# A change to a kernel

A Trainium2 kernel in raw Bass. Each change is traced through the code before it is run; then its result is given, and at the end why.

## The inputs

From the reference program:

~~~python
kernel_name = 'mk_flamingo_gated_d1_seqx_r4_84fd6c'
~~~

The reference program's inputs, by name, type and shape:

~~~text
x: float32 [4, 1024, 256]
ctx_768: float32 [4, 77, 192]
g_xattn: float32 [1]
g_ffn: float32 [1]
L0_xattn_ln1_g: float32 [256]
L0_xattn_ln1_b: float32 [256]
L0_xattn_ln2_g: float32 [192]
L0_xattn_ln2_b: float32 [192]
L0_xattn_Wq: float32 [256, 256]
L0_xattn_bq: float32 [256]
L0_xattn_Wk: float32 [192, 256]
L0_xattn_bk: float32 [256]
L0_xattn_Wv: float32 [192, 256]
L0_xattn_bv: float32 [256]
L0_xattn_Wo: float32 [256, 256]
L0_xattn_bo: float32 [256]
L0_ffn_gate_w: float32 [256, 8]
L0_ffn_gate_b: float32 [8]
L0_ffn_w1: float32 [8, 256, 1024]
L0_ffn_b1: float32 [8, 1024]
L0_ffn_w2: float32 [8, 1024, 256]
L0_ffn_b2: float32 [8, 256]
~~~

## The kernel

This version passes the check below. Parts that the changes do not touch are left out, as marked.

~~~python
import concourse.bass as bass
from concourse import mybir
from contextlib import ExitStack
def gated_attention_and_routed_experts(
    nc, x, ctx_768, g_xattn, g_ffn, ln1_g, ln1_b, ln2_g, ln2_b, Wq, bq, Wk, bk, Wv, bv, Wo, bo,
    gate_w, gate_b, w1, b1, w2, b2, out,
):
    F32, F16, I32, U32 = mybir.dt.float32, mybir.dt.float16, mybir.dt.int32, mybir.dt.uint32
    ALU = mybir.AluOpType
    ACT = mybir.ActivationFunctionType
    AX = mybir.AxisListType
    ds = bass.ds
    P = 128
    B, L, D = x.shape
    _, LC, DC = ctx_768.shape
    E, _, H = w1.shape
    KO = 2
    T = L // P
    NT = B * T
    ND = D // P
    NH = H // P
# ... lines 22 to 26 left out
    PS = HT * P
    S = (KO * B * L + E * (PS - 1)) // PS
    SP = HT * S + 2
# ... lines 30 to 35 stand in the diff
    U = 4
    LOOPS = (S - 3) // U
    HC = 512 // PS
    NHB = NH // HC
    assert ND == 2 and NBLK == 2 and B * L == 4096 and LC <= P and NC <= 512
    xrows = nc.dram_tensor("xrows", (B * L + P, XW), F32, kind="Internal").ap()
    sums = nc.dram_tensor("sums", (B * L + P, D), F32, kind="Internal").ap()
    with ExitStack() as ctx:
        def sb(name, shape, dt=F32):
            return ctx.enter_context(nc.sbuf_tensor(name, shape, dt))
        def sem(name):
            return ctx.enter_context(nc.semaphore(name))
        bank = [ctx.enter_context(nc.psum_tensor(f"bank{i}", [P, 512], F32)) for i in range(8)]
        w1h = sb("w1h", [P, E * ND * H], F16)
        w1l = sb("w1l", [P, E * ND * H], F16)
        w2h = sb("w2h", [P, E * NH * D], F16)
        w2l = sb("w2l", [P, E * NH * D], F16)
        RAW = ND * H + NH * D
        pool0 = sb("pool0", [P, 2 * RAW])
        raw = [pool0[:, i * RAW:(i + 1) * RAW] for i in range(2)]
# ... lines 56 to 75 left out
        ones = sb("ones", [P, P])
        ones16 = sb("ones16", [P, P], F16)
        zero16 = sb("zero16", [P, P], F16)
        before16 = sb("before16", [P, P], F16)
        iotaR = sb("iotaR", [P, P], F16)
        iotaJ = sb("iotaJ", [P, E * JE], F16)
        iota_e = sb("iota_e", [P, E])
# ... lines 83 to 93 left out
        tg = sb("tg", [P, 2])
# ... lines 95 to 99 left out
        gbr = sb("gbr", [P, E])
# ... lines 101 to 129 left out
        xb = [sb(f"xb{i}", [P, T, D]) for i in range(1)]
        xext = sb("xext", [P, T, XW])
        xhat = [xext[:, i, 0:D] for i in range(T)]
# ... lines 133 to 139 left out
        mv = sb("mv", [P, T, 2])
        vv = sb("vv", [P, T])
        rs = sb("rs", [P, T])
# ... lines 143 to 146 left out
        lg = sb("lg", [P, T, E])
        lgd = sb("lgd", [P, T, E])
        ex = sb("ex", [P, T, E])
        mx = sb("mx", [P, T, 8])
        ix = sb("ix", [P, T, 8], U32)
        ixf = sb("ixf", [P, KO, T])
        oh = sb("oh", [P, KO, T, E])
        msk = sb("msk", [P, T, E])
        msk16 = sb("msk16", [P, T, E], F16)
        gs = sb("gs", [P, T])
        gr = sb("gr", [P, T])
        ge = sb("ge", [P, T, E])
        macc = sb("macc", [P, E], F16)
        msum = sb("msum", [P, E])
        ohp = sb("ohp", [P, KO * T, E])
        lp = sb("lp", [P, KO * T])
        lpi = sb("lpi", [P, KO * T], I32)
        ri = sb("ri", [P, KO * T], I32)
        ji = sb("ji", [P, KO * T], I32)
        rf = sb("rf", [P, KO * T])
        jf = sb("jf", [P, KO * T])
# ... lines 168 to 175 stand in the diff
        bnd2 = sb("bnd2", [P, 2], I32)
        sclr = sb("sclr", [P, 2])
        scl = sb("scl", [P, 2])
        gg = sb("gg", [P, 1])
        b1raw = sb("b1raw", [P, E * NH])
# ... lines 181 to 204 left out
        s_const = sem("s_const")
        s_zrow = sem("s_zrow")
        s_zst = sem("s_zst")
# ... lines 208 to 215 left out
        s_b1k = sem("s_b1k")
# ... lines 217 to 246 left out
        s_rs = sem("s_rs")
        s_nm = sem("s_nm")
        s_xhat = sem("s_xhat")
# ... lines 250 to 262 left out
        s_xn = sem("s_xn")
        s_t2 = sem("s_t2")
        s_xnT = sem("s_xnT")
        s_lg = sem("s_lg")
        s_lgb = sem("s_lgb")
        s_mx8 = sem("s_mx8")
        s_ix = sem("s_ix")
        s_ixf = sem("s_ixf")
        s_lgd = sem("s_lgd")
        s_ex = sem("s_ex")
        s_oh = sem("s_oh")
        s_msk = sem("s_msk")
        s_m16 = sem("s_m16")
        s_gs = sem("s_gs")
        s_gr = sem("s_gr")
        s_gtg = sem("s_gtg")
# ... lines 279 to 285 stand in the diff
        s_lpi = sem("s_lpi")
        s_ri = sem("s_ri")
        s_ji = sem("s_ji")
        s_rf = sem("s_rf")
        s_cf = sem("s_cf")
# ... lines 291 to 296 stand in the diff
        s_nrm = sem("s_nrm")
        s_nrmc = sem("s_nrmc")
        s_bnd = sem("s_bnd")
# ... lines 300 to 341 left out
        g_turn = sem("g_turn")
# ... lines 343 to 346 left out
        s_raw = [sem(f"s_raw{k}") for k in range(EB)]
        g_xg = [sem(f"g_xg{u}") for u in range(U)]
        def tile_tokens(ap, b):
            return ap[ds(b * L, L), :].rearrange("(p i) d -> p i d", p=P)
# ... lines 351 to 354 left out
        def some(count):
            return not (isinstance(count, int) and count <= 0)
# ... lines 357 to 360 left out
        def _(sp):
            def row(ap, n):
                return ap.rearrange("(a n) -> a n", a=1).to_broadcast([P, n])
            sp.dma_start(ctx_s[0:LC, :, :], ctx_768.rearrange("b l d -> l b d")).then_inc(s_ctx, 16)
            sp.dma_start(ln2r[:, 0, :], row(ln2_g, DC)).then_inc(s_ctx, 16)
            sp.dma_start(ln2r[:, 1, :], row(ln2_b, DC)).then_inc(s_ctx, 16)
            for j, g in enumerate((g_xattn, g_ffn)):
                sp.dma_start(gates_in[:, j:j + 1], row(g, 1)).then_inc(s_small, 16)
            sp.dma_start(bor, row(bo, D)).then_inc(s_small, 16)
            sp.dma_start(gbr[:], row(gate_b, E)).then_inc(s_small, 16)
            with nc.allow_non_contiguous_dma(reason="columns of small vectors"):
                for dst, src in ((ln1c[:, 0:ND], ln1_g), (ln1c[:, ND:2 * ND], ln1_b), (bqc[:], bq),
                                 (bkc[:], bk), (bvc[:], bv)):
                    sp.dma_start(dst, src.rearrange("(c p) -> p c", p=P)).then_inc(s_small, 16)
            for dst, src in ((Wk_s, Wk), (Wv_s, Wv)):
                sp.dma_start(dst[:, 0, :], src[0:P, :]).then_inc(s_w, 16)
                sp.dma_start(dst[0:DC2, 1, :], src[P:DC, :]).then_inc(s_w, 16)
            for dst, src in ((Wq_s, Wq), (Wo_s, Wo), (gw_s, gate_w)):
                sp.dma_start(dst[:], src.rearrange("(c p) n -> p c n", p=P)).then_inc(s_w, 16)
            sp.dma_start(b1row, b1.rearrange("e (c p) -> (e c) p", p=P)).then_inc(s_b1, 16)
            sp.dma_start(xb[0][:], tile_tokens(x_rows, 0)).then_inc(s_x, 16)
            def load_x(b):
                sp.dma_start(xb[0][:], tile_tokens(x_rows, b)).then_inc(s_x, 16)
            def load_expert(b, k):
                sp.dma_start(raw[k][:, 0:ND * H].rearrange("p (c h) -> p c h", c=ND),
                             w1_v[:, ds((b * EB + k) * ND, ND), :]).then_inc(s_raw[k], 16)
                sp.dma_start(raw[k][:, ND * H:].rearrange("p (c h) -> p c h", c=NH),
                             w2_v[:, ds((b * EB + k) * NH, NH), :]).then_inc(s_raw[k], 16)
                sp.dma_start(b2s[:, ds((b * EB + k) * D, D)],
                             b2[ds(b * EB + k, 1), :].to_broadcast([P, D])).then_inc(s_raw[k], 16)
            def store_x1(b):
# ... lines 392 to 399 stand in the diff
            load_expert(0, 0)
            load_expert(0, 1)
            def next_batch(b):
                store_x1(b)
# ... lines 404 to 412 stand in the diff
            with sp.Fori(1, B - 1) as b:
# ... lines 414 to 426 stand in the diff
            g.memset(xext[:, 0, :], 0.0).then_inc(s_zrow, 1)
            g.memset(ident[:], 0.0).then_inc(s_const, 1)
            g.memset(ones[:], 1.0).then_inc(s_const, 1)
            g.memset(incl[:], 1.0).then_inc(s_const, 1)
            g.memset(own_e[:], 1.0).then_inc(s_const, 1)
            g.memset(ones16[:], 1.0).then_inc(s_const, 1)
            g.memset(zero16[:], 0.0).then_inc(s_const, 1)
# ... lines 434 to 439 stand in the diff
                   allow_small_or_imprecise_dtypes=True).then_inc(s_const, 1)
            g.iota(iota_e[:], [[1, E]], base=0, channel_multiplier=0,
                   allow_small_or_imprecise_dtypes=True).then_inc(s_const, 1)
            g.iota(iota_s[:], [[1, SP]], base=0, channel_multiplier=0,
                   allow_small_or_imprecise_dtypes=True).then_inc(s_const, 1)
            hb_ = B // 2
            g.iota(tokv[:, 0:hb_ * T], [[L, hb_], [1, T]], base=-B * L // 2, channel_multiplier=T,
                   allow_small_or_imprecise_dtypes=True).then_inc(s_const, 1)
# ... lines 448 to 454 stand in the diff
                            pattern=[[1, P]], channel_multiplier=-1).then_inc(s_cst2, 1)
            g.affine_select(out=incl[:], in_=incl[:], compare_op=ALU.is_ge, fill=0.0, base=0,
                            pattern=[[1, E], [-1, E]], channel_multiplier=0).then_inc(s_cst2, 1)
# ... lines 458 to 461 left out
                            pattern=[[-P, NBLK], [JE, E]], channel_multiplier=-1).then_inc(s_cst3, 1)
            pool.wait_ge(s_mv2, 2)
            g.tensor_tensor(rs2[0:LC, :], rs2[0:LC, :], neghalf[0:LC, 0:B], ALU.pow).then_inc(s_rs2, 1)
# ... lines 465 to 474 stand in the diff
                    g.tensor_tensor(rs[:, lo:hi], vv[:, lo:hi], neghalf[:, lo:hi], ALU.pow).then_inc(s_rs3, 1)
                root(b, 1)
# ... lines 477 to 484 stand in the diff
                for h in range(HT):
                    g.tensor_copy(idx[u * HT + h][:], idx_tab[:, ds(s * HT + h, 1)]).then_inc(g_ix, 1)
                pool.wait_ge(g_ix, (s + 1) * HT)
                pool.sem_inc(g_turn)
                for h in range(HT):
                    g.indirect_dma_start(out=xg[u][:, h, :], out_offset=None, in_=xrows,
                                         in_offset=bass.IndirectOffsetOnAxis(ap=idx[u * HT + h][:, 0:1], axis=0)
                                         ).then_inc(g_xg[u], 16)
            def scatter(s, u):
                at = [idx_out[u % 2 * HT + h] for h in range(HT)]
                for h in range(HT):
                    g.tensor_copy(at[h][:], idx_tab[:, ds(s * HT + h, 1)]).then_inc(g_ix2, 1)
                pool.wait_ge(g_ix2, (s + 1) * HT)
                pool.wait_ge(g_y2, s + 1)
                for h in range(HT):
                    if some(s * HT + h):
                        pool.wait_ge(g_out, (s * HT + h) * 16)
                    pool.sem_inc(g_turn)
                    g.indirect_dma_start(out=sums, out_offset=bass.IndirectOffsetOnAxis(ap=at[h][:, 0:1], axis=0),
                                         in_=y2[u % 2][:, h, :], in_offset=None, compute_op=ALU.add).then_inc(g_out, 16)
            for s in range(U):
                gather(s, s)
            def step(s, u, i=None, last=False):
# ... lines 508 to 523 left out
        def _(act):
            a = nc.scalar
            act.wait_ge(s_small, 16 * 9)
            a.activation(tg[:], gates_in[:], ACT.Tanh).then_inc(s_tanh, 1)
# ... lines 528 to 537 left out
            a.copy(b1raw[:], bank[7][:, 0:E * NH]).then_inc(s_b1c, 1)
# ... lines 539 to 544 left out
            for c in range(ND):
                act.wait_ge(s_kq, c + 1)
# ... lines 547 to 569 stand in the diff
                    act.wait_ge(s_p2, b * T)
# ... lines 571 to 578 stand in the diff
                        act.wait_ge(s_sc, b * T + i - 1)
                    else:
                        if some(b * T):
                            act.wait_ge(s_lg, b * T)
# ... lines 583 to 604 stand in the diff
                if some(NHB * (s - 1)):
                    act.wait_ge(g_mm1, NHB * (s - 1))
                a.copy(xh[u % 2], bank[6 + u % 2][:, 0:ND * PS]).then_inc(g_xh, 1)
            def h_hi(s, u):
                for j in range(NHB):
                    act.wait_ge(g_hb, NHB * s + j + 1)
                    if some(s - 1):
                        act.wait_ge(g_mm2, s - 1)
                    a.activation(hh[u % 2][:, j * 512:(j + 1) * 512], hb[j], ACT.Relu).then_inc(g_hh, 1)
            def y_scale(s, u):
                act.wait_ge(g_y1, s + 1)
                act.wait_ge(g_q, s + 1)
                if some((s - 1) * HT * 16):
                    act.wait_ge(g_out, (s - 1) * HT * 16)
                for h in range(HT):
# ... lines 620 to 627 stand in the diff
                if not (isinstance(s, int) and s + 1 >= S):
                    h_hi(s + 1, u + 1)
# ... lines 630 to 640 left out
        def _(dve):
            v = nc.vector
            def first_norms(b):
                dve.wait_ge(s_x, (b + 1) * 16)
                for lo, hi in PARTS:
                    for i in range(lo, hi):
                        v.bn_stats(st[:, i, :], xb[0][:, i, :]).then_inc(s_st, 1)
                    dve.wait_ge(s_st, b * T + hi)
                    v.memset(tick[:], 0)
                    for i in range(lo, hi):
                        v.bn_aggr(mv[:, i, :], st[:, i, :]).then_inc(s_mv, 1)
                    dve.wait_ge(s_mv, b * T + hi)
                    v.tensor_scalar(vv[:, lo:hi], mv[:, lo:hi, 1], 1.0 + EPS, EPS * EPS, ALU.mult, ALU.add).then_inc(s_vv, 1)
# ... lines 654 to 656 left out
            dve.wait_ge(s_st2, B)
            for b in range(B):
# ... lines 659 to 665 stand in the diff
                v.tensor_scalar(ctx_s[0:LC, b, :], ctx_s[0:LC, b, :], mv2[0:LC, b, 0:1], rs2[0:LC, b:b + 1],
                                ALU.subtract, ALU.mult).then_inc(s_x2, 1)
            dve.wait_ge(s_x2, B)
            v.tensor_tensor(ctx_s[0:LC, :, :], ctx_s[0:LC, :, :],
                            ln2r[0:LC, 0:1, :].to_broadcast([LC, B, DC]), ALU.mult).then_inc(s_x2g, 1)
            dve.wait_ge(s_x2g, 1)
            v.tensor_tensor(ctx_s[0:LC, :, :], ctx_s[0:LC, :, :],
                            ln2r[0:LC, 1:2, :].to_broadcast([LC, B, DC]), ALU.add).then_inc(s_x2b, 1)
            v.tensor_copy(pnum[:], jpos_i[:]).then_inc(s_pn, 1)
            dve.wait_ge(s_pn, 1)
            v.tensor_scalar(empty[:], pnum[:], float(B * L // 2 + 1), None, ALU.add).then_inc(s_pn, 1)
# ... lines 677 to 681 left out
            v.tensor_tensor(uq[:], bank[7][:, 0:ND], bqc[:], ALU.add).then_inc(s_uc, 1)
            dve.wait_ge(s_b1c, 1)
            v.tensor_copy(b1s[:], b1raw[:]).then_inc(s_b1k, 1)
            first_norms(0)
            dve.wait_ge(s_tanh, 1)
            for b in range(B):
                dve.wait_ge(s_vo, b + 1)
                v.tensor_tensor(VO[0:LC, b * D:(b + 1) * D], bank[b % 2][0:LC, 0:D], bor[0:LC, :], ALU.add).then_inc(s_voc, 1)
            dve.wait_ge(s_voc, B)
            v.tensor_scalar(VO[0:LC, :], VO[0:LC, :], tg[0:LC, 0:1], None, ALU.mult).then_inc(s_vob, 1)
            def norms_of_expert(b, k):
                e = b * EB + k
                dve.wait_ge(s_nrm, e + 1)
# ... lines 695 to 697 left out
            def scales(b, k):
                e = b * EB + k
                dve.wait_ge(s_pow, e + 1)
                v.scalar_tensor_tensor(bnd[:, 0:1], nrm[:, 0:1], float(D) ** 0.5, nrm[:, 2:3], ALU.mult,
                                       ALU.add).then_inc(s_bnd, 1)
# ... lines 703 to 708 left out
                v.reciprocal(sclr[:], bnd2[:].bitcast(F32)).then_inc(s_sclr, 1)
# ... lines 710 to 712 left out
                v.tensor_scalar(scl[:, 0:1], sclr[:, 0:1], 2.0 ** 14, None, ALU.mult)
                v.tensor_scalar(scl[:, 1:2], sclr[:, 1:2], 2.0 ** 13, None, ALU.mult).then_inc(s_scl, 1)
            def lo_scales(b, k):
                e = b * EB + k
                dve.wait_ge(s_scl, e + 1)
                v.tensor_tensor(gg[:], scl[:, 0:1], scl[:, 1:2], ALU.mult).then_inc(s_gg, 1)
                v.tensor_scalar(b1s[:, ds(e * NH, NH)], b1s[:, ds(e * NH, NH)], scl[:, 0:1], None, ALU.mult).then_inc(s_b1e, 1)
                dve.wait_ge(s_gg, e + 1)
                v.reciprocal(inv[:, ds(e, 1)], gg[:]).then_inc(s_inve, 1)
                v.tensor_scalar(b2s[:, ds(e * D, D)], b2s[:, ds(e * D, D)], gg[:], None, ALU.mult).then_inc(s_b2e, 1)
            def lo_piece(b, k, n, pieces=T):
                e = b * EB + k
                j, m = divmod(n, pieces // 2)
                wh, wl, size = ((w1h, w1l, ND * H), (w2h, w2l, NH * D))[j]
                w = size // (pieces // 2)
                if m == 0:
                    dve.wait_ge(s_hi1, 2 * e + j + 1)
                ins = v.scalar_tensor_tensor(wl[:, ds(e * size + m * w, w)],
                                             raw[k][:, j * ND * H + m * w:j * ND * H + (m + 1) * w], scl[:, j:j + 1],
                                             wh[:, ds(e * size + m * w, w)], ALU.mult, ALU.subtract)
                if n == pieces - 1:
                    ins.then_inc(s_lo, 1)
            def lo_parts(b, k):
# ... lines 736 to 741 stand in the diff
                    v.tensor_tensor(ohp[:, k * T:(k + 1) * T, :], oh[:, k, :, :],
                                    bank[4][:, 128:128 + T * E].rearrange("p (t e) -> p t e", t=T), ALU.mult).then_inc(s_ohp, 1)
                dve.wait_ge(s_ohp, 2 * (b + 1))
                v.tensor_reduce(lp[:], ohp[:], AX.X, ALU.add).then_inc(s_lp, 1)
                v.tensor_reduce(msum[:], msk[:].rearrange("p t e -> p e t"), AX.X, ALU.add).then_inc(s_msum, 1)
# ... lines 747 to 749 left out
                v.tensor_tensor(macc[:], macc[:], msum[:], ALU.add).then_inc(s_macc, 1)
# ... lines 751 to 754 left out
                v.tensor_copy(rf[:], ri[:]).then_inc(s_rf, 1)
# ... lines 756 to 758 left out
                v.scalar_tensor_tensor(cf[:], ixf[:].rearrange("p k t -> p (k t)"), float(JE), jf[:], ALU.mult,
                                       ALU.add).then_inc(s_cf, 1)
                dve.wait_ge(s_cf, b + 1)
# ... lines 762 to 770 stand in the diff
            def residual(b, i):
                dve.wait_ge(s_o, b * T + i + 1)
                v.scalar_tensor_tensor(xb[0][:, i, :], bank[2 + i % 2][:, 0:D], rsum[:, i:i + 1], xb[0][:, i, :],
                                       ALU.mult, ALU.add).then_inc(s_x1, 1)
            def stats3(b, i):
                dve.wait_ge(s_x1, b * T + i + 1)
                v.bn_stats(st[:, i, :], xb[0][:, i, :]).then_inc(s_st3, 1)
                if i == PARTS[0][1] - 1:
                    variance3(b, 0)
            def variance3(b, f):
                lo, hi = PARTS[f]
                dve.wait_ge(s_st3, b * T + hi)
                v.memset(tick[:], 0)
                for i in range(lo, hi):
                    v.bn_aggr(mv[:, i, :], st[:, i, :]).then_inc(s_mv3, 1)
                dve.wait_ge(s_mv3, b * T + hi)
# ... lines 787 to 813 stand in the diff
                dve.wait_ge(s_pr, (b + 1) * T)
                v.reciprocal(rsum[:], psum_p[:]).then_inc(s_rsum, 1)
# ... lines 816 to 831 left out
                for i in range(T):
                    for f, (lo, hi) in enumerate(PARTS):
                        if i == lo:
                            dve.wait_ge(s_rs3, NPT * b + f + 1)
                    v.tensor_scalar(xext[:, i, 0:D], xb[0][:, i, :], mv[:, i, 0:1], rs[:, i:i + 1], ALU.subtract,
                                    ALU.mult).then_inc(s_xn, 1)
# ... lines 838 to 880 stand in the diff
            dve.wait_ge(s_cnt, 1)
            v.tensor_scalar(ntf[:], bank[5][:, 0:E], float(PS - 1), None, ALU.add).then_inc(s_r1, 1)
# ... lines 883 to 890 left out
            v.tensor_tensor(cum, incl[:], ntf[:].rearrange("p (a e) -> p a e", a=1).to_broadcast([P, E, E]),
                            ALU.mult).then_inc(s_r2, 1)
            dve.wait_ge(s_r2, 1)
            v.tensor_reduce(endf[:], cum, AX.X, ALU.add).then_inc(s_r3, 1)
            dve.wait_ge(s_r3, 1)
            v.tensor_tensor(begf[:], endf[:], ntf[:], ALU.subtract).then_inc(s_r4, 1)
            dve.wait_ge(s_r4, 1)
            dve.wait_ge(s_cst3, 1)
            for j, src in enumerate((begf, ntf)):
                v.tensor_tensor(pick[:, j, :, :], own_e[:], src[:].rearrange("p (a e) -> p a e", a=1).to_broadcast(
                    [P, NBLK, E]), ALU.mult).then_inc(s_r5, 1)
            dve.wait_ge(s_r5, 2)
            v.tensor_reduce(picked[:], pick, AX.X, ALU.add).then_inc(s_r6, 1)
            dve.wait_ge(s_r6, 1)
            v.tensor_scalar(tgt[:], picked[:, 0, :], jpos[:, 0:1], None, ALU.add).then_inc(s_r7, 1)
            v.tensor_scalar(bad[:], picked[:, 1, :], jpos[:, 0:1], 1000.0, ALU.is_le, ALU.mult).then_inc(s_r7, 1)
            dve.wait_ge(s_r7, 2)
            v.tensor_tensor(tgv[:], tgt[:], bad[:], ALU.add).then_inc(s_r8, 1)
# ... lines 909 to 937 left out
            def x_lo(s, u, i=None):
                e = dve.value_load(eid[0:1, ds(s * HT, 1)], min_val=0, max_val=E - 1)
                if some(s - 3):
                    dve.wait_ge(g_y2, s - 3)
                dve.wait_ge(g_xg[u % U], (turn_of(s, u, i) + 1) * HT * 16)
                v.tensor_tensor(q[u % U][:], xg[u % U][:, :, ds(e + D, 1)].rearrange("p h a -> p (h a)"),
                                inv[:, ds(e, 1)].to_broadcast([P, HT]), ALU.mult).then_inc(g_q, 1)
                dve.wait_ge(g_xh, s + 1)
                v.tensor_tensor(xl[u % 2], bank[6 + u % 2][:, 0:ND * PS], xh[u % 2], ALU.subtract).then_inc(g_xl, 1)
            def h_parts(s, u, first=False):
                e = dve.value_load(eid[0:1, ds(s * HT, 1)], min_val=0, max_val=E - 1)
                pb = u % 2
                for j in range(NHB):
# ... lines 951 to 953 left out
                    v.tensor_tensor(hb[j].rearrange("p (c t) -> p c t", c=HC),
                                    bank[j][:, :].rearrange("p (c t) -> p c t", c=HC),
                                    b1s[:, ds(e * NH + HC * j, HC)].rearrange("p (c a) -> p c a", a=1).to_broadcast([P, HC, PS]),
                                    ALU.add).then_inc(g_hb, 1)
                for j in range(NHB):
                    dve.wait_ge(g_hh, NHB * s + j + 1)
                    v.scalar_tensor_tensor(hl[pb][:, j * 512:(j + 1) * 512], hb[j], 0.0, hh[pb][:, j * 512:(j + 1) * 512],
                                           ALU.max, ALU.subtract).then_inc(g_hl, 1)
            def y_sum(s, u, i=None):
                e = dve.value_load(eid[0:1, ds(s * HT, 1)], min_val=0, max_val=E - 1)
                if some(s - 1):
                    dve.wait_ge(g_y2, s - 1)
                dve.wait_ge(g_mm2, s + 1)
                v.tensor_tensor(y1[u % 2], bank[4 + u % 2][:, :].rearrange("p (h d) -> p h d", h=HT),
# ... lines 968 to 975 stand in the diff
                if not (isinstance(s, int) and s + 1 >= S):
                    h_parts(s + 1, u + 1)
# ... lines 978 to 986 left out
        def _(pe):
# ... lines 988 to 1006 left out
            t.transpose(bank[7][:, 0:E * NH], b1row, ident[0:E * NH, 0:E * NH]).then_inc(s_b1T, 1)
# ... lines 1008 to 1037 left out
            pe.wait_ge(s_kqc, ND)
            def norms(b, k):
                e = b * EB + k
# ... lines 1041 to 1053 stand in the diff
                    pe.wait_ge(ready, b * T + i + 1)
                    if some(b * T + i - 1 if i >= 2 else b * T):
                        pe.wait_ge(free, b * T + i - 1 if i >= 2 else b * T)
                    for c in range(ND):
                        mm = t.transpose(bank[i % 2][:, c * P:(c + 1) * P], src[:, c * P:(c + 1) * P], ident[:])
                    mm.then_inc(done, 1)
                def scores(i):
# ... lines 1061 to 1063 left out
                    else:
                        if some(b * T):
                            pe.wait_ge(s_x1, b * T)
                    o = bank[2 + i % 2][:, 0:LC]
                    for c in range(ND):
                        t.matmul(o, xT[i % 2][:, c, :], KQ[c][:, ds(b * LC, LC)], start=c == 0, stop=False)
                    t.matmul(o, ones[0:1, :], cst[0:1, ds(b * LC, LC)], start=False, stop=True).then_inc(s_sc, 1)
                if some(b * T):
                    pe.wait_ge(s_xnT, b * T)
# ... lines 1073 to 1080 stand in the diff
                norms(b, 0)
                def attend(i):
                    pe.wait_ge(s_prT, b * T + i + 1)
# ... lines 1084 to 1087 left out
                    t.matmul(bank[2 + i % 2][:, 0:D], prT[i % 2][0:LC, :], VO[0:LC, ds(b * D, D)], start=True,
# ... lines 1089 to 1099 left out
                def logits(i):
                    pe.wait_ge(s_xnT, b * T + i + 1)
                    if i == 0:
                        if some(2 * b):
# ... lines 1104 to 1107 left out
                    mm.then_inc(s_lg, 1)
                pe.wait_ge(s_prT, (b + 1) * T)
                for i in range(T):
                    turn(xext[:, i, :], i, s_xn, s_t2, s_xnT)
# ... lines 1112 to 1130 stand in the diff
                mm = t.matmul(bank[6 + k][:, 0:P], zero16[:], zero16[:], start=False, stop=True)
            mm.then_inc(s_ltt, 1)
            pe.wait_ge(s_macc, B)
            t.matmul(bank[5][:, 0:E], ones16[:], macc[:], start=True, stop=True).then_inc(s_cnt, 1)
# ... lines 1135 to 1141 left out
            def turn_rows(s, u, i=None):
                pe.wait_ge(g_xg[u % U], (turn_of(s, u, i) + 1) * HT * 16)
                if some(s - 1):
                    pe.wait_ge(g_xl, s - 1)
                for c in range(ND):
                    for h in range(HT):
                        mm = t.transpose(bank[6 + u % 2][:, c * PS + h * P:c * PS + (h + 1) * P],
                                         xg[u % U][:, h, c * P:(c + 1) * P], ident[:])
                mm.then_inc(g_T, 1)
            def expert_of(s):
                return pe.value_load(eid[0:1, ds(s * HT, 1)], min_val=0, max_val=E - 1)
            def hidden(s, u, e):
                pb = u % 2
                pe.wait_ge(g_xl, s + 1)
                for j in range(NHB):
                    if some(NHB * (s - 1) + j + 1):
                        pe.wait_ge(g_hb, NHB * (s - 1) + j + 1)
                    for c2 in range(HC):
                        c = HC * j + c2
                        o = bank[j][:, c2 * PS:(c2 + 1) * PS]
                        for dc in range(ND):
                            at = ds(e * (ND * H) + (dc * H + c * P), P)
# ... lines 1164 to 1166 left out
                            mm = t.matmul(o, w1l[:, at], xh[pb][:, xs], start=False, stop=dc == ND - 1)
                    mm.then_inc(g_mm1, 1)
            def output(s, u, e):
                pb = u % 2
                if some(s - 1):
                    pe.wait_ge(g_y1, s - 1)
                pe.wait_ge(g_hl, NHB * (s + 1))
                for h in range(HT):
                    o = bank[4 + pb][:, h * D:(h + 1) * D]
                    for c in range(NH):
                        at = ds(e * (NH * D) + c * D, D)
                        hs = slice(c * PS + h * P, c * PS + (h + 1) * P)
                        t.matmul(o, hh[pb][:, hs], w2h[:, at], start=c == 0, stop=False)
                        t.matmul(o, hh[pb][:, hs], w2l[:, at], start=False, stop=False)
# ... lines 1181 to 1188 stand in the diff
                after = None
                if not (isinstance(s, int) and s + 1 >= S):
                    after = expert_of(s + 1)
# ... lines 1192 to 1226 left out
~~~

## The check

Each version is built for the chip and then run in the instruction-level simulator with its race detector on. The run must end, and the outputs must be finite and agree with the reference within bounds. A version can fail by a data race, a semaphore race, a deadlock, NaN or inf, wrong values, a read of memory that it has not written, or a refusal by the build. The simulator fills memory that was never written with NaN and refuses most reads of bytes that still belong to an earlier tile.

## Change 1, to the kernel above

~~~diff
--- before.py
+++ after.py
@@ -30,6 +30,8 @@
     XW = D + E
     PARTS = ((0, T // 2), (T // 2, T))
     NPT = len(PARTS)
+    LAG = 3
+    HOTS = [range(3 * i, KO * T if i == T - LAG - 1 else 3 * i + 3) for i in range(T - LAG)]
     EPS = 1e-5
     SCALE = float(Wq.shape[1]) ** -0.5
     EB = E // B
@@ -168,8 +170,9 @@
         cf = sb("cf", [P, KO * T])
         Roh = [sb(f"Roh{i}", [P, P], F16) for i in range(2)]
         Joh = [sb(f"Joh{i}", [P, E * JE], F16) for i in range(2)]
-        ssq = sb("ssq", [P, 4])
+        ssq = sb("ssq", [P, 6])
         tick = sb("tick", [P, 1])
+        gtick = sb("gtick", [P, 1])
         bsq = sb("bsq", [P, NH])
         nrm = sb("nrm", [P, 3])
         bnd = sb("bnd", [P, 2])
@@ -279,7 +282,8 @@
         s_ge = sem("s_ge")
         s_gx = sem("s_gx")
         s_outd = sem("s_outd")
-        s_xrd = sem("s_xrd")
+        s_xrx = sem("s_xrx")
+        s_xrg = sem("s_xrg")
         s_pos = sem("s_pos")
         s_ohp = sem("s_ohp")
         s_lp = sem("s_lp")
@@ -291,6 +295,7 @@
         s_msum = sem("s_msum")
         s_macc = sem("s_macc")
         s_R = sem("s_R")
+        s_J = sem("s_J")
         s_inv = sem("s_inv")
         s_ltt = sem("s_ltt")
         s_ssq = sem("s_ssq")
@@ -392,8 +397,11 @@
                 sp.wait_ge(s_x1, (b + 1) * T)
                 sp.dma_start(tile_tokens(sums, b), xb[0][:]).then_inc(s_outd, 16)
             def store_rows(b):
+                sp.wait_ge(s_xn, (b + 1) * T)
+                sp.dma_start(tile_tokens(xrows, b)[:, :, 0:D], xext[:, :, 0:D]).then_inc(s_xrx, 16)
+            def store_gates(b):
                 sp.wait_ge(s_gx, b + 1)
-                sp.dma_start(tile_tokens(xrows, b), xext[:]).then_inc(s_xrd, 16)
+                sp.dma_start(tile_tokens(xrows, b)[:, :, D:XW], xext[:, :, D:XW]).then_inc(s_xrg, 16)
             sp.wait_ge(s_zrow, 1)
             sp.dma_start(xrows[B * L:B * L + P, :], xext[:, 0, :]).then_inc(s_zst, 16)
             sp.dma_start(sums[B * L:B * L + P, :], xext[:, 0, 0:D]).then_inc(s_zst, 16)
@@ -404,9 +412,10 @@
                 sp.wait_ge(s_outd, (b + 1) * 16)
                 sp.wait_ge(s_xn, (b + 1) * T)
                 load_x(b + 1)
+                store_rows(b)
                 sp.wait_ge(s_lo, 2 * b + 1)
                 load_expert(b + 1, 0)
-                store_rows(b)
+                store_gates(b)
                 sp.wait_ge(s_lo, 2 * b + 2)
                 load_expert(b + 1, 1)
             next_batch(0)
@@ -414,13 +423,15 @@
                 next_batch(b)
             store_x1(B - 1)
             store_rows(B - 1)
+            store_gates(B - 1)
             sp.wait_ge(g_out, S * HT * 16)
             for b in range(B):
                 sp.dma_start(out_rows[b * L:(b + 1) * L, :].rearrange("(p r) d -> p (r d)", p=P),
                              sums[b * L:(b + 1) * L, :].rearrange("(p r) d -> p (r d)", p=P)).then_inc(s_final, 16)
             sp.wait_ge(s_final, B * 16)
             sp.wait_ge(s_outd, B * 16)
-            sp.wait_ge(s_xrd, B * 16)
+            sp.wait_ge(s_xrx, B * 16)
+            sp.wait_ge(s_xrg, B * 16)
         @block.gpsimd
         def _(pool):
             g = nc.gpsimd
@@ -434,6 +445,7 @@
             g.memset(neghalf[:], -0.5).then_inc(s_const, 1)
             g.memset(half[:], 0.5).then_inc(s_const, 1)
             g.memset(macc[:], 0.0).then_inc(s_const, 1)
+            g.memset(ssq[:], 0.0).then_inc(s_const, 1)
             g.iota(iotaR[:], [[1, P]], base=0, channel_multiplier=0,
                    allow_small_or_imprecise_dtypes=True).then_inc(s_const, 1)
             g.iota(iotaJ[:], [[1, E * JE]], base=0, channel_multiplier=0,
@@ -448,7 +460,7 @@
             g.iota(tokv[:, hb_ * T:], [[L, hb_], [1, T]], base=1, channel_multiplier=T,
                    allow_small_or_imprecise_dtypes=True).then_inc(s_const, 1)
             g.iota(jpos_i[:], [[0, 1]], base=0, channel_multiplier=1).then_inc(s_const, 1)
-            pool.wait_ge(s_const, 16)
+            pool.wait_ge(s_const, 17)
             g.affine_select(out=ident[:], in_=ident[:], compare_op=ALU.not_equal, fill=1.0, base=0,
                             pattern=[[-1, P]], channel_multiplier=1).then_inc(s_cst2, 1)
             g.affine_select(out=before16[:], in_=ones16[:], compare_op=ALU.is_ge, fill=0.0, base=-1,
@@ -465,10 +477,27 @@
             def root(b, k):
                 pool.wait_ge(s_nrmc, b * EB + k + 1)
                 g.tensor_tensor(nrm[:], nrm[:], half[:, 0:1].to_broadcast([P, 3]), ALU.pow).then_inc(s_pow, 1)
+            def place_hots(b):
+                pool.wait_ge(s_cf, b + 1)
+                for n in range(KO * T):
+                    if n >= 2:
+                        pool.wait_ge(s_inv, b * KO * T + n - 1)
+                    g.tensor_scalar(Roh[n % 2][:], iotaR[:], rf[:, n:n + 1], None, ALU.is_equal).then_inc(s_R, 1)
             def norms(b):
                 for f, (lo, hi) in enumerate(PARTS):
                     pool.wait_ge(s_vv, NPT * b + f + 1)
                     g.tensor_tensor(rs[:, lo:hi], vv[:, lo:hi], neghalf[:, lo:hi], ALU.pow).then_inc(s_rs, 1)
+                    if f == 0:
+                        pool.wait_ge(s_zst, 32)
+                        if some(b * 16):
+                            pool.wait_ge(s_xrx, b * 16)
+                    pool.wait_ge(s_rs, NPT * b + f + 1)
+                    g.memset(gtick[:], 0)
+                    for i in range(lo, hi):
+                        g.tensor_scalar(xhat[i], xb[0][:, i, :], mv[:, i, 0:1], rs[:, i:i + 1], ALU.subtract,
+                                        ALU.mult).then_inc(s_xhat, 1)
+                if not isinstance(b, int):
+                    place_hots(b - 1)
                 root(b, 0)
                 for f, (lo, hi) in enumerate(PARTS):
                     pool.wait_ge(s_vv3, NPT * b + f + 1)
@@ -477,8 +506,10 @@
             norms(0)
             with pool.Fori(1, B) as b:
                 norms(b)
+            place_hots(B - 1)
             pool.wait_ge(s_idx, 1)
-            pool.wait_ge(s_xrd, B * 16)
+            pool.wait_ge(s_xrx, B * 16)
+            pool.wait_ge(s_xrg, B * 16)
             pool.wait_ge(s_outd, B * 16)
             pool.wait_ge(s_zst, 32)
             def gather(s, u):
@@ -547,23 +578,30 @@
                 a.activation(KQ[c][:], bank[4 + c][:, 0:NC], ACT.Copy, scale=ln1s[:, c:c + 1]).then_inc(s_kqc, 1)
             act.wait_ge(s_cp, 1)
             a.mul(cst[:], bank[6][0:1, 0:NC], SCALE).then_inc(s_cc, 1)
-            def squares(b, k):
-                act.wait_ge(s_raw[k], (b + 1) * 48)
-                if some(b * EB + k):
-                    act.wait_ge(s_nrm, b * EB + k)
-                if k == 0:
-                    act.wait_ge(s_b1k, 1)
-                for j, junk in enumerate((w1l, w2l)):
-                    src = raw[k][:, j * ND * H:(j + 1) * ND * H]
-                    a.activation(junk[:, ds((b * EB + k) * ND * H, ND * H)], src, ACT.Square, accum_out=ssq[:, j:j + 1])
-                a.activation(bsq[:], b1raw[:, ds((b * EB + k) * NH, NH)], ACT.Square,
-                             accum_out=ssq[:, 2:3]).then_inc(s_ssq, 1)
+            def squares(b, k, part):
+                e = b * EB + k
+                if part == 0:
+                    act.wait_ge(s_raw[k], (b + 1) * 48)
+                    if some(e):
+                        act.wait_ge(s_nrm, e)
+                    if k == 0:
+                        act.wait_ge(s_b1k, 1)
+                j, m = part % 2, part // 2
+                n = ND * H // 2
+                a.activation((w1l, w2l)[j][:, ds(e * 2 * n + m * n, n)],
+                                   raw[k][:, (2 * j + m) * n:(2 * j + m + 1) * n], ACT.Square,
+                                   accum_out=ssq[:, 3 * m + j:3 * m + j + 1])
+                if part == 3:
+                    a.activation(bsq[:], b1raw[:, ds(e * NH, NH)], ACT.Square, accum_out=ssq[:, 2:3]).then_inc(s_ssq, 1)
             def hi_parts(b, k):
                 act.wait_ge(s_scl, b * EB + k + 1)
                 a.activation(w1h[:, ds((b * EB + k) * ND * H, ND * H)], raw[k][:, 0:ND * H], ACT.Copy,
                              scale=scl[:, 0:1]).then_inc(s_hi1, 1)
                 a.activation(w2h[:, ds((b * EB + k) * NH * D, NH * D)], raw[k][:, ND * H:], ACT.Copy,
                              scale=scl[:, 1:2]).then_inc(s_hi1, 1)
+            def gate_exp(b):
+                act.wait_ge(s_lgd, b + 1)
+                a.activation(ex[:], lgd[:], ACT.Exp).then_inc(s_ex, 1)
             def softmax_exp(b, i):
                 act.wait_ge(s_nm, b * T + i + 1)
                 if some(b * T):
@@ -571,8 +609,7 @@
                 a.activation(pr[i], bank[2 + i % 2][:, 0:LC], ACT.Exp, bias=nms[:, i:i + 1],
                              accum_out=psum_p[:, i:i + 1]).then_inc(s_pr, 1)
             def batch(b):
-                if not isinstance(b, int):
-                    squares(b, 0)
+                last = None if isinstance(b, int) else b - 1
                 for i in range(T):
                     act.wait_ge(s_t1, b * T + i + 1)
                     if i >= 2:
@@ -583,22 +620,28 @@
                     a.copy(xT[i % 2][:], bank[i % 2][:, 0:ND * P].rearrange("p (c t) -> p c t", c=ND)).then_inc(s_xT, 1)
                     if i >= 2:
                         softmax_exp(b, i - 2)
+                    if last is not None:
+                        if i == 1:
+                            gate_exp(last)
+                        if i in (2, 3, 4, 5):
+                            squares(b, 0, i - 2)
                 softmax_exp(b, T - 2)
                 softmax_exp(b, T - 1)
                 hi_parts(b, 0)
-                squares(b, 1)
+                for part in range(4):
+                    squares(b, 1, part)
                 for i in range(T):
                     act.wait_ge(s_t2, b * T + i + 1)
                     if i >= 2:
                         act.wait_ge(s_lg, b * T + i - 1)
                     a.copy(xT[i % 2][:], bank[i % 2][:, 0:ND * P].rearrange("p (c t) -> p c t", c=ND)).then_inc(s_xnT, 1)
-                act.wait_ge(s_lgd, b + 1)
-                a.activation(ex[:], lgd[:], ACT.Exp).then_inc(s_ex, 1)
                 hi_parts(b, 1)
-            squares(0, 0)
+            for part in range(4):
+                squares(0, 0, part)
             batch(0)
             with act.Fori(1, B) as b:
                 batch(b)
+            gate_exp(B - 1)
             act.wait_ge(s_lo, 2 * B)
             def x_hi(s, u):
                 act.wait_ge(g_T, s + 1)
@@ -620,8 +663,8 @@
                     ins = a.activation(y2[u % 2][:, h, :], y1[u % 2][:, h, :], ACT.Copy, scale=q[u % U][:, h:h + 1])
                 ins.then_inc(g_y2, 1)
             x_hi(0, 0)
+            x_hi(1, 1)
             h_hi(0, 0)
-            x_hi(1, 1)
             def step(s, u, i=None):
                 if not (isinstance(s, int) and s + 2 >= S):
                     x_hi(s + 2, u)
@@ -659,7 +702,7 @@
                 ins = v.bn_aggr(mv2[0:LC, b, :], st2[0:LC, b, :])
             ins.then_inc(s_mv2, 1)
             dve.wait_ge(s_mv2, 1)
-            dve.wait_ge(s_const, 16)
+            dve.wait_ge(s_const, 17)
             v.tensor_scalar(rs2[0:LC, :], mv2[0:LC, :, 1], EPS, None, ALU.add).then_inc(s_mv2, 1)
             dve.wait_ge(s_rs2, 1)
             for b in range(B):
@@ -736,6 +779,44 @@
                 lo_scales(b, k)
                 for n in range(2):
                     lo_piece(b, k, n, 2)
+            def choices(b):
+                dve.wait_ge(s_lg, (b + 1) * T)
+                v.tensor_tensor(lg[:], bank[4][:, 0:T * E].rearrange("p (t e) -> p t e", t=T),
+                                gbr[:].rearrange("p (a e) -> p a e", a=1).to_broadcast([P, T, E]), ALU.add).then_inc(s_lgb, 1)
+                dve.wait_ge(s_lgb, b + 1)
+                v.memset(tick[:], 0)
+                for i in range(T):
+                    v.max(mx[:, i, :], lg[:, i, :]).then_inc(s_mx8, 1)
+                dve.wait_ge(s_mx8, (b + 1) * T)
+                v.memset(tick[:], 0)
+                for i in range(T):
+                    v.max_index(ix[:, i, :], mx[:, i, :], lg[:, i, :]).then_inc(s_ix, 1)
+                v.tensor_tensor(lgd[:], lg[:], mx[:, :, 0:1].to_broadcast([P, T, E]), ALU.subtract).then_inc(s_lgd, 1)
+                dve.wait_ge(s_ix, (b + 1) * T)
+                v.tensor_copy(ixf[:].rearrange("p k t -> p t k"), ix[:, :, 0:KO]).then_inc(s_ixf, 1)
+                dve.wait_ge(s_ixf, b + 1)
+                for k in range(KO):
+                    v.tensor_tensor(oh[:, k, :, :], iota_e[:].rearrange("p (a e) -> p a e", a=1).to_broadcast([P, T, E]),
+                                    ixf[:, k, :].rearrange("p (t a) -> p t a", a=1).to_broadcast([P, T, E]),
+                                    ALU.is_equal).then_inc(s_oh, 1)
+                dve.wait_ge(s_oh, 2 * (b + 1))
+                v.tensor_tensor(msk[:], oh[:, 0, :, :], oh[:, 1, :, :], ALU.add).then_inc(s_msk, 1)
+                dve.wait_ge(s_msk, b + 1)
+                v.tensor_copy(msk16[:], msk[:]).then_inc(s_m16, 1)
+            def gates(b):
+                dve.wait_ge(s_ex, b + 1)
+                v.tensor_reduce(gs[:], ex[:], AX.X, ALU.add).then_inc(s_gs, 1)
+                v.tensor_tensor(ge[:], ex[:], msk[:], ALU.mult).then_inc(s_ge, 1)
+                dve.wait_ge(s_gs, b + 1)
+                v.reciprocal(gr[:], gs[:]).then_inc(s_gr, 1)
+                dve.wait_ge(s_gr, b + 1)
+                v.tensor_scalar(gr[:], gr[:], tg[:, 1:2], None, ALU.mult).then_inc(s_gtg, 1)
+                dve.wait_ge(s_gtg, b + 1)
+                dve.wait_ge(s_ge, b + 1)
+                if some(b * 16):
+                    dve.wait_ge(s_xrg, b * 16)
+                v.tensor_tensor(xext[:, :, D:XW], ge[:], gr[:].rearrange("p (t a) -> p t a", a=1).to_broadcast([P, T, E]),
+                                ALU.mult).then_inc(s_gx, 1)
             def places(b):
                 dve.wait_ge(s_pos, b + 1)
                 for k in range(KO):
@@ -762,9 +843,8 @@
             def one_hots(b, n):
                 if n >= 2:
                     dve.wait_ge(s_inv, b * KO * T + n - 1)
-                v.tensor_scalar(Roh[n % 2][:], iotaR[:], rf[:, n:n + 1], None, ALU.is_equal)
                 v.tensor_scalar(Joh[n % 2][:], iotaJ[:], cf[:, n:n + 1], tokv[:, ds(b * T + n % T, 1)],
-                                ALU.is_equal, ALU.mult).then_inc(s_R, 1)
+                                ALU.is_equal, ALU.mult).then_inc(s_J, 1)
             def row_max(b, i):
                 dve.wait_ge(s_sc, b * T + i + 1)
                 v.tensor_reduce(nms[:, i:i + 1], bank[2 + i % 2][:, 0:LC], AX.X, ALU.max, negate=True).then_inc(s_nm, 1)
@@ -787,27 +867,25 @@
                 v.tensor_scalar(vv[:, lo:hi], mv[:, lo:hi, 1], EPS, None, ALU.add).then_inc(s_vv3, 1)
             def batch(b):
                 last = None if isinstance(b, int) else b - 1
-                if last is not None:
+                if last is None:
+                    for i in range(2, T):
+                        row_max(b, i - 2)
+                else:
                     first_norms(b)
+                    choices(last)
+                    gates(last)
+                    row_max(b, 0)
                     places(last)
+                    row_max(b, 1)
                     lo_scales(last, 1)
-                for i in range(T):
-                    if i == 0:
-                        dve.wait_ge(s_zst, 32)
-                        if some(b * 16):
-                            dve.wait_ge(s_xrd, b * 16)
-                    for f, (lo, hi) in enumerate(PARTS):
-                        if i == lo:
-                            dve.wait_ge(s_rs, NPT * b + f + 1)
-                    v.tensor_scalar(xhat[i], xb[0][:, i, :], mv[:, i, 0:1], rs[:, i:i + 1], ALU.subtract,
-                                    ALU.mult).then_inc(s_xhat, 1)
-                    if last is not None:
-                        one_hots(last, 2 * i)
-                        one_hots(last, 2 * i + 1)
-                    if i >= 2:
-                        row_max(b, i - 2)
-                    if last is not None:
-                        lo_piece(last, 1, i)
+                    for i in range(LAG, T):
+                        for n in HOTS[i - LAG]:
+                            one_hots(last, n)
+                        if i > LAG:
+                            row_max(b, i - 2)
+                        lo_piece(last, 1, i - LAG)
+                    for n in range(T - LAG, T):
+                        lo_piece(last, 1, n)
                 row_max(b, T - 2)
                 row_max(b, T - 1)
                 norms_of_expert(b, 0)
@@ -838,43 +916,11 @@
                 norms_of_expert(b, 1)
                 lo_parts(b, 0)
                 scales(b, 1)
-                dve.wait_ge(s_lg, (b + 1) * T)
-                v.tensor_tensor(lg[:], bank[4][:, 0:T * E].rearrange("p (t e) -> p t e", t=T),
-                                gbr[:].rearrange("p (a e) -> p a e", a=1).to_broadcast([P, T, E]), ALU.add).then_inc(s_lgb, 1)
-                dve.wait_ge(s_lgb, b + 1)
-                v.memset(tick[:], 0)
-                for i in range(T):
-                    v.max(mx[:, i, :], lg[:, i, :]).then_inc(s_mx8, 1)
-                dve.wait_ge(s_mx8, (b + 1) * T)
-                v.memset(tick[:], 0)
-                for i in range(T):
-                    v.max_index(ix[:, i, :], mx[:, i, :], lg[:, i, :]).then_inc(s_ix, 1)
-                v.tensor_tensor(lgd[:], lg[:], mx[:, :, 0:1].to_broadcast([P, T, E]), ALU.subtract).then_inc(s_lgd, 1)
-                dve.wait_ge(s_ix, (b + 1) * T)
-                v.tensor_copy(ixf[:].rearrange("p k t -> p t k"), ix[:, :, 0:KO]).then_inc(s_ixf, 1)
-                dve.wait_ge(s_ixf, b + 1)
-                for k in range(KO):
-                    v.tensor_tensor(oh[:, k, :, :], iota_e[:].rearrange("p (a e) -> p a e", a=1).to_broadcast([P, T, E]),
-                                    ixf[:, k, :].rearrange("p (t a) -> p t a", a=1).to_broadcast([P, T, E]),
-                                    ALU.is_equal).then_inc(s_oh, 1)
-                dve.wait_ge(s_oh, 2 * (b + 1))
-                v.tensor_tensor(msk[:], oh[:, 0, :, :], oh[:, 1, :, :], ALU.add).then_inc(s_msk, 1)
-                dve.wait_ge(s_msk, b + 1)
-                v.tensor_copy(msk16[:], msk[:]).then_inc(s_m16, 1)
-                dve.wait_ge(s_ex, b + 1)
-                v.tensor_reduce(gs[:], ex[:], AX.X, ALU.add).then_inc(s_gs, 1)
-                v.tensor_tensor(ge[:], ex[:], msk[:], ALU.mult).then_inc(s_ge, 1)
-                dve.wait_ge(s_gs, b + 1)
-                v.reciprocal(gr[:], gs[:]).then_inc(s_gr, 1)
-                dve.wait_ge(s_gr, b + 1)
-                v.tensor_scalar(gr[:], gr[:], tg[:, 1:2], None, ALU.mult).then_inc(s_gtg, 1)
-                dve.wait_ge(s_gtg, b + 1)
-                dve.wait_ge(s_ge, b + 1)
-                v.tensor_tensor(xext[:, :, D:XW], ge[:], gr[:].rearrange("p (t a) -> p t a", a=1).to_broadcast([P, T, E]),
-                                ALU.mult).then_inc(s_gx, 1)
             batch(0)
             with dve.Fori(1, B) as b:
                 batch(b)
+            choices(B - 1)
+            gates(B - 1)
             places(B - 1)
             for n in range(KO * T):
                 one_hots(B - 1, n)
@@ -968,8 +1014,8 @@
                                 b2s[:, ds(e * D, D)].rearrange("p (a d) -> p a d", a=1).to_broadcast([P, HT, D]),
                                 ALU.add).then_inc(g_y1, 1)
             x_lo(0, 0)
+            x_lo(1, 1)
             h_parts(0, 0, first=True)
-            x_lo(1, 1)
             def step(s, u, i=None):
                 if not (isinstance(s, int) and s + 2 >= S):
                     x_lo(s + 2, u + 2, i)
@@ -1041,13 +1087,26 @@
                 pe.wait_ge(s_ssq, e + 1)
                 if some(e):
                     pe.wait_ge(s_nrmc, e)
-                t.matmul(bank[5][:, 0:3], ones[:], ssq[:, 0:3], start=True, stop=True).then_inc(s_nrm, 1)
+                t.matmul(bank[5][:, 0:3], ones[:], ssq[:, 0:3], start=True, stop=False)
+                t.matmul(bank[5][:, 0:3], ones[:], ssq[:, 3:6], start=False, stop=True).then_inc(s_nrm, 1)
             def invert(b, n):
                 pe.wait_ge(s_R, b * KO * T + n + 1)
+                pe.wait_ge(s_J, b * KO * T + n + 1)
                 for k in range(NBLK):
                     mm = t.matmul(bank[6 + k][:, 0:P], Joh[n % 2][:, k * P:(k + 1) * P], Roh[n % 2][:], start=False,
                                   stop=False)
                 mm.then_inc(s_inv, 1)
+            def positions(b):
+                pe.wait_ge(s_m16, b + 1)
+                pe.wait_ge(s_lgb, b + 1)
+                if some(b):
+                    pe.wait_ge(s_macc, b)
+                pos = bank[4][:, 128:128 + T * E].rearrange("p (t e) -> p t e", t=T)
+                t.matmul(pos, before16[:], msk16[:], start=True, stop=False)
+                for j in range(1, T):
+                    t.matmul(pos[:, j:T, :], ones16[:], msk16[:, 0:T - j, :], start=False, stop=False)
+                t.matmul(pos, ones16[:], macc[:].rearrange("p (a e) -> p a e", a=1).to_broadcast([P, T, E]),
+                         start=False, stop=True).then_inc(s_pos, 1)
             def batch(b):
                 last = None if isinstance(b, int) else b - 1
                 def turn(src, i, ready, done, free):
@@ -1073,8 +1132,11 @@
                 for i in range(T):
                     turn(xhat[i], i, s_xhat, s_t1, s_xT)
                     if last is not None:
-                        invert(last, 2 * i)
-                        invert(last, 2 * i + 1)
+                        if i == 2:
+                            positions(last)
+                        if i >= LAG:
+                            for n in HOTS[i - LAG]:
+                                invert(last, n)
                     if i >= 1:
                         scores(i - 1)
                 scores(T - 1)
@@ -1112,19 +1174,10 @@
                     if i >= 1:
                         logits(i - 1)
                 logits(T - 1)
-                pe.wait_ge(s_m16, b + 1)
-                pe.wait_ge(s_lgb, b + 1)
-                if some(b):
-                    pe.wait_ge(s_macc, b)
-                pos = bank[4][:, 128:128 + T * E].rearrange("p (t e) -> p t e", t=T)
-                t.matmul(pos, before16[:], msk16[:], start=True, stop=False)
-                for j in range(1, T):
-                    t.matmul(pos[:, j:T, :], ones16[:], msk16[:, 0:T - j, :], start=False, stop=False)
-                t.matmul(pos, ones16[:], macc[:].rearrange("p (a e) -> p a e", a=1).to_broadcast([P, T, E]),
-                         start=False, stop=True).then_inc(s_pos, 1)
             batch(0)
             with pe.Fori(1, B) as b:
                 batch(b)
+            positions(B - 1)
             for n in range(KO * T):
                 invert(B - 1, n)
             for k in range(NBLK):
@@ -1181,8 +1234,8 @@
                         mm = t.matmul(o, hl[pb][:, hs], w2h[:, at], start=False, stop=c == NH - 1)
                 mm.then_inc(g_mm2, 1)
             turn_rows(0, 0)
+            turn_rows(1, 1)
             hidden(0, 0, expert_of(0))
-            turn_rows(1, 1)
             def step(s, u, e, i=None):
                 if not (isinstance(s, int) and s + 2 >= S):
                     turn_rows(s + 2, u + 2, i)
~~~

### Trace

1. Hunks in order.
- LAG = 3 and HOTS are added. ssq grows to 6 columns and gtick is new. s_xrd splits into s_xrx and s_xrg; s_J is added.
- SP: store_rows writes columns 0:D after s_xn. store_gates writes D:XW after s_gx.
- Pool: memset of ssq, s_const becomes 17, place_hots writes Roh, and norms now writes xhat.
- ACT: squares is split into four parts, gate_exp moves to i == 1 of the next batch, and x_hi(1,1) is hoisted.
- DVE: choices and gates move into the next batch, one_hots keeps Joh only, xhat leaves, and x_lo(1,1) is hoisted.
- PE: two-matmul norms, invert waits s_J too, positions moves to i == 2 of the next batch, and turn_rows(1,1) is hoisted.

2. HOTS coverage. T = 8 fits the previous pairs 2i, 2i+1 and `i in (2, 3, 4, 5)`. The ranges are 0-2, 3-5, 6-8, 9-11 and 12-15, so all 16 appear once. lo_piece gets 0..4 and then 5..7. Row maxima in batch 0 are 0..5 then 6, 7. In later batches they are 0, 1, then 2..5, then 6, 7. Counts agree.

3. Is ssq safe? Column 5 is written only by the memset. ACT's first write to ssq follows `act.wait_ge(s_b1k, 1)`, and DVE gives s_b1k after `dve.wait_ge(s_const, 17)`. Column 2 adds column 5 = 0; columns 0 and 1 add 3 and 4. Both matmuls write the same three columns of bank 5, the first with start, the second accumulating. The half slices `(2 * j + m) * n` tile raw, since both weights have 2H columns. Seventeen increments on s_const match one added memset.

4. Can batch 1 deadlock?
- DVE does first_norms(1), choices(0), then gates(0), which needs s_ex. ACT gives it after copying tiles 0 and 1, needing Pool's xhat and PE's t1 only.
- row_max(1,0) needs scores(0), which PE reaches at i = 1. places(0) needs s_pos, which PE gives at i = 2 after turn(2), needing one xT copy.
- Pool's place_hots(0) waits s_cf 1, given by places(0), and all xhat of the batch come earlier.
- one_hots 2 waits for invert 0, and PE reaches that at i = 3. one_hots 5 waits for invert 3 at PE i = 4, behind turn(4), which needs ACT's copy of tile 2, and scores(2), which needs softmax 0. Both are available.
- At i = 7, one_hots 12..15 pair with PE's inverts 12..15 behind scores(5), which needs softmax 3 from row_max 3. No cycle appears.

5. SP order: store_gates(0) waits s_gx 1, given in DVE batch 1 by gates(0), which needs no later SP load. ACT's squares(1,0) needs raw[0], issued before store_gates. gates(1) waits s_xrg 16, from store_gates(0). Closed.

6. Roh, Joh and rf. Pool and DVE both wait `s_inv >= b*16 + n - 1` before reusing a slot, and PE waits on s_R and s_J. rf is overwritten by the next places, after DVE saw scores(6), which follows inverts 12..15 and so the last s_R. Ordered.

7. Bank 4. positions starts with start=True, clearing bits over the logits columns, but it waits s_lgb, so those were read. The next logits wait some(2 * b); the semaphore line is left out and unchanged. DVE has read the positions before row_max(b, 1), well before the batch's logits.

8. The moved xhat write. Pool writes `xhat[i]`, which is xext[:, i, 0:D]. These bytes held xn of the previous batch. Who read xn? SP's store_rows(b-1), closed by `pool.wait_ge(s_xrx, b * 16)`, and PE's `turn(xext[:, i, :], i, s_xn, s_t2, s_xnT)`, for i = 0..7. What tells Pool that those transposes are done?

9. Before the change, xhat was written by DVE, which had passed `dve.wait_ge(s_lg, (b + 1) * T)` at the end of the earlier batch. The last logits follow all transposes on PE, so that wait covered them. Now this wait sits in choices(last), after first_norms(b).

10. Pool's waits before xhat of batch 1 are s_vv 3, s_zst 32, s_xrx 16 and s_rs 3, plus those of norms(0) and of the set-up before it.
- s_vv 3 comes from first_norms(1), which waits s_x 32 and then its own s_st. It precedes choices(0) in DVE order.
- s_x 32 comes from load_x(1), which waits s_x1, s_outd 16 and s_xn 8.
- s_xrx 16 comes from store_rows(0), which waits s_xn 8.
- s_xn says xn was written, not that PE read it.

11. Does the tail of DVE batch 0 help? After the xn loop come norms_of_expert(0,1), lo_parts(0,0) and scales(0,1). They wait s_nrm 2, s_hi1 up to 2, s_scl, s_gg and s_pow 2. ACT gives hi_parts(0,0) and squares(0,1) before its xnT copies. On PE the xn loop is followed only by logits(T-1) and the removed position block, so norms(b,1) is not behind it; its exact line is left out. Hence s_nrm 2 does not cover the transposes. Pool's root(0,1) waits s_nrmc 2, with the same reach. The unprinted lines of `norms_of_expert` and `scales` are unchanged.

12. Could the other engines close it? PE's turn(2) of the xn loop waits on ACT's copies, which come after the large squares(0,1), so PE may be well behind while DMA stores and DVE go on. Nothing printed makes Pool, SP or DVE wait on s_t2, s_xnT or s_lg before xhat of batch 1. Pool at tile 0 and PE reading xext[:, 7, 0:D], or even tile 0, have no ordering edge. The Trainium skill's overview page says engines run independently and meet only through semaphores, so this is a write-after-read race in SBUF.

13. Remaining places. Pool's xb and mv reads are followed by PE's t1 and then residual's s_o chain, so they are ordered. Gate columns D:XW are disjoint from xhat. The hoisted x_hi(1,1), x_lo(1,1) and turn_rows(1,1) use slot 1 with no prior user. positions(B-1), gate_exp(B-1) and place_hots(B-1) match in the tail.

14. Weighing: counts and queues run through, and values are right if timing is kind. The unordered pair is Pool's xhat write for batch b against PE's transposes of xn for batch b-1, opened when the s_lg wait moved behind first_norms and the writer changed engine. A detector following semaphore order should report it. The forecast is a data race.

Verdict before the run: it fails with a data race (chance of passing: 8 in 100).

### Result

The version failed with a data race.

~~~text
RaceCondition: Single-core race (core 0)
WRITE(xext) without proper synchronization with prior op READ(xext) which is PE instruction #102, but this WRITE is only synchronized with PE instructions through #101.
Prior Instruction I-3665 :  PE Matmult wait:S[s_xn]>=1 out=[dt.float32@bank0_set:[[512, 128], [1, 128]]] in=[dt.float32@ident_set:[[128, 128], [1, 128]], dt.float32@xext_set:[[2112, 128], [1, 128]]] start_tensor_calc=True stop_tensor_calc=True is_transpose=True tile_size=(128, 128) tile_position=(0, 0) 
Current Instruction I-283 :  PL TensorScalarPtr out=[dt.float32@xext_set:[[2112, 128], [1, 256]]] in=[dt.float32@xb0_set:[[2048, 128], [1, 256]], dt.float32@mv_set:[[16, 128], [1, 1]], dt.float32@rs_set:[[8, 128], [1, 1]]] op0=AluOpType.subtract reverse0=False op1=AluOpType.mult reverse1=False apply_transpose=False is_tensor_scalar_addr=False is_scalar_tensor_tensor=False is_tensor_tensor_scan=False negate_second_output=False  update:S[s_xhat]++1
~~~

## Trying a fix

Step 14, from steps 8 to 12, already names this pair. PE #102, I-3665 waiting `s_xn` >= 1, is the first transpose of the xn loop; Pool's I-283 is the `xhat[i]` write, ordered only through PE #101. Pool must wait for `s_t2` to reach `b * T`.

~~~diff
--- before.py
+++ after.py
@@ -492,4 +492,5 @@
                         if some(b * 16):
                             pool.wait_ge(s_xrx, b * 16)
+                            pool.wait_ge(s_t2, b * T)
                     pool.wait_ge(s_rs, NPT * b + f + 1)
                     g.memset(gtick[:], 0)
~~~

Each `turn` of the xn loop raises `s_t2` once, after its last transpose, so `b * T` covers every read of the earlier batch. Pool has already given that batch's `s_rs3` and `root(b, 1)`, so PE can reach the count without Pool. Later increments depend on this batch's `s_rs3`, which follows the wait. The remaining risk is a second race or a stall in the moved gate, position or one-hot code, whose neighbours are partly left out. Chance of passing: 83 in 100.

The patched version passed the check.

The pass confirms that `pool.wait_ge(s_t2, b * T)` closes the reported pair, and the check found no second fault or stall behind it; the patched version was not run on a chip. The wait is a real order, so the patch cures. It orders a little more than the race asks: Pool's first tile now waits for all eight tiles' transposes of the earlier batch, where its own would do. No other printed place needs mending. The rest of the change stays.

## Why change 1 failed

A write must be ordered after every read of the old contents. The message states the rule, and the race detector enforces it. A store's completion, or the semaphore that says xn was written, does not order PE's read.

Before the change DVE wrote xhat, after its own `dve.wait_ge(s_lg, (b + 1) * T)` in the earlier batch, and those logits follow all eight tiles' transposes on PE.

The result on a chip could be wrong too, since PE from tile 2 on waits for ACT's copies, while nothing made Pool wait for those transposes. The failing version was not run on a chip.

The trace in hindsight. Steps 8 to 12 decided it; the cause is the reported one.

Step 4 is false in "needing Pool's xhat and PE's t1 only": the first two copies also wait `act.wait_ge(s_lg, b * T)`, 8 in the second batch. That is harmless, as earlier logits need nothing later.

Step 13 is false in "slot 1 with no prior user": `invert` accumulates in `bank[6 + k]`, so bank 7 was used. Its evacuation is in left-out lines.

Step 12 reaches the right pair, but its picture of DVE going on during `squares(0, 1)` holds only up to the end of DVE's xn loop, not into batch 1. DVE's `norms_of_expert(0, 1)` waits `s_nrm` 2, which needs `s_ssq` 2 from the end of those squares, and `first_norms(1)` with its `s_vv` comes later in DVE's queue. The open window is only the time after the squares, in which PE and ACT work through the eight tiles.

Step 7's bank 4 reuse and step 11's place of `norms(b, 1)` rested on left-out lines; the message's #101 supports the latter. The operand shapes (8 columns of `rs`, 2048 of `xb0`) confirm T = 8 from step 2. The patched version's pass supports the deadlock and coverage checks.

To carry over. When a buffer's write moves to another engine, or a wait moves later in its old writer's queue, list every reader of the old contents and find a wait on the new writer (or, for its own reads, an explicit drain) that, directly or through other engines' waits, follows each read. A semaphore saying the data was written or stored does not by itself cover a third engine's read.
